# A change to a kernel

A Trainium2 kernel in raw Bass. Each change is traced through the code before it is run; then its result is given, and at the end why.

## The inputs

From the reference program:

~~~python
kernel_name = 'mk_conv_seq_d1_conv_nchw512_e7a863'
_drawn_inputs = setup_inputs
def setup_inputs(seed: int = 0):
    np.random.seed(seed)
    _w = jnp.asarray
    def _rec_inputs():
        import jax
        import jax.numpy as jnp
        _gk = jax.random.key(seed)
        x = -0.0001732 + 1 * jax.random.normal(jax.random.fold_in(_gk, 1), (4, 512, 48, 48), jnp.float32)
        return x
    x = _rec_inputs()
    def _L0_conv_setup():
        import jax, jax.numpy as jnp
        import numpy as np
        import math
        C = 512
        N_HEADS = 8
        N_GROUPS = 32
        EPS = 1e-05
        key = jax.random.key(seed)
        k1, k2, k3 = jax.random.split(key, 3)
        B, H, W = (4, 48, 48)
        x = jax.random.normal(k1, (B, C, H, W), dtype=jnp.float32)
        gn_w = jnp.ones((C,), jnp.float32)
        gn_b = jnp.zeros((C,), jnp.float32)
        qkv_w = jax.random.normal(k2, (3 * C, C), jnp.float32) * (1.0 / math.sqrt(C))
        qkv_b = jnp.zeros((3 * C,), jnp.float32)
        proj_w = jax.random.normal(k3, (C, C), jnp.float32) * (1.0 / math.sqrt(C))
        proj_b = jnp.zeros((C,), jnp.float32)
        return {'x': x, 'gn_w': gn_w, 'gn_b': gn_b, 'qkv_w': qkv_w, 'qkv_b': qkv_b, 'proj_w': proj_w, 'proj_b': proj_b}
    _L0_conv_all = _L0_conv_setup()
    _L0_conv_in = {k: v for k, v in _L0_conv_all.items() if k in ('gn_w', 'gn_b', 'qkv_w', 'qkv_b', 'proj_w', 'proj_b', )}
    del _L0_conv_all
    return {
        "x": x,
        "L0_conv_gn_w": _L0_conv_in["gn_w"],
        "L0_conv_gn_b": _L0_conv_in["gn_b"],
        "L0_conv_qkv_w": _L0_conv_in["qkv_w"],
        "L0_conv_qkv_b": _L0_conv_in["qkv_b"],
        "L0_conv_proj_w": _L0_conv_in["proj_w"],
        "L0_conv_proj_b": _L0_conv_in["proj_b"],
    }
def setup_inputs(seed=0):
    import zlib
    import numpy as np
    out = dict(_drawn_inputs(seed))
    spreads = {'L0_conv_gn_w': (1.0, 0.2),
     'L0_conv_gn_b': (0.0, 0.1),
     'L0_conv_qkv_b': (0.0, 0.1),
     'L0_conv_proj_b': (0.0, 0.1)}
    factors = {}
    for name, (base, spread) in spreads.items():
        noise = np.random.default_rng([zlib.crc32(name.encode()), seed]).standard_normal(out[name].shape)
        drawn = base * np.exp(spread * noise) if base else spread * noise
        out[name] = jnp.asarray(drawn.astype(out[name].dtype))
    for name, factor in factors.items():
        out[name] = (out[name] * factor).astype(out[name].dtype)
    return out
~~~

## The kernel

This version passes the check below. Parts that the changes do not touch are left out, as marked.

~~~python
import concourse.bass as bass
from concourse import mybir
from contextlib import ExitStack
def attention_block_program(nc, x, gn_w, gn_b, wqkv_t, bqk, bv, wproj_t, bproj, att, out):
    fp32 = mybir.dt.float32
    fp32r = mybir.dt.float32r
    ALU = mybir.AluOpType
    ACT = mybir.ActivationFunctionType
    AX = mybir.AxisListType
    B, C, T = x.shape
    H = 8
    D = C // H
    CT = C // 128
    GROUP = C // 32
    EPS = 1e-5
    SCALE = float(D) ** -0.5
    PAIRS = H // 2
    N = 384
    CH = T // N
    QT = N // 128
    KT = T // 128
    STEPS = KT * CH
    BSTEPS = PAIRS * STEPS
    GS = 2
    SLOTS = STEPS // GS
    BLOCKS = PAIRS * CH
    BLOCK_SLOTS = KT // GS
    ADDS = KT - 1
    VG = KT // 3
    RING = 8
    PRIMED = 1
    PJ = CH * CT
    XPARTS = 3
    XW = T // XPARTS
    XITEMS = CT * XPARTS
    PIECES = 4
    FIN_AFTER = 2
    AHEAD = KT + 6
    UNIT_KEYS = (256, 512)
    EARLY_Q = 2
    PROBS_PRIMED = AHEAD + 1
    INNER, LAST = range(2)
    PARTS = 4
    SPREAD = (((0, 0, 2), (1, 2, 4)), ((3, 0, 1), (4, 1, 2), (5, 2, 4)), ((6, 0, 1), (7, 1, 2), (8, 2, 4)))
    LAST_OWN_Q = (((0, 0, 2), (1, 2, 4)), ((3, 0, 2), (4, 2, 4)), ((5, 0, 2), (6, 2, 4)), ((7, 0, 2), (8, 2, 4)))
    LAST_RUNS = ((13, (1, 1, 2)), (16, (1, 1, 1, 1)),
                 *((r + d, n) for r in (21, 30, 39) for d, n in ((0, (1, 1, 2)), (3, (1, 1, 2)), (6, (2, 2)))),
                 *((r, (2, 2)) for r in (48, 50, 52)))
    STATS_AT, STATS_EVERY = 44, 2
    MEAN_SLOT, VAR_SLOT, COEF_SLOT = 38, 47, 49
    NORM_AT, NORM_EVERY = 18, 2
    COEF_AT = (PAIRS - 2) * SLOTS + COEF_SLOT
    SPLIT_AT = 43
    def kind_of(p):
        return LAST if p == PAIRS - 1 else INNER
    def batch_plan(more_batches):
        before, after = ([[] for _ in range(PAIRS * SLOTS)] for _ in range(2))
        def whole(at, s, key):
            at[s].append((key, 0, PARTS))
        for p in range(PAIRS):
            s0, kind = p * SLOTS, kind_of(p)
            own_q = [("q", p, c) for c in range(EARLY_Q, CH)]
            next_k = [("k", p + 1, c) for c in range(CH)]
            next_q = [("q", p + 1, c) for c in range(EARLY_Q)]
            next_v = [("v", p + 1, g) for g in range(VG)]
            if kind == INNER:
                for n, key in enumerate(own_q + next_k + next_q + next_v):
                    for s, a, b in SPREAD[n % 3]:
                        before[s0 + n // 3 * BLOCK_SLOTS + s].append((key, a, b))
            else:
                for key, parts in zip(own_q, LAST_OWN_Q):
                    for s, a, b in parts:
                        before[s0 + s].append((key, a, b))
                if more_batches:
                    for key, (s, parts) in zip(next_k + next_q + next_v, LAST_RUNS):
                        done = 0
                        for n in parts:
                            before[s0 + s].append((key, done, done + n))
                            s, done = s + 1, done + n
            if p == PAIRS - 2 and more_batches:
                whole(before, s0 + MEAN_SLOT, ("groupmean", PAIRS, 0))
                whole(before, s0 + VAR_SLOT, ("groupvar", PAIRS, 0))
            for j in range(CH):
                if (p, j) != (PAIRS - 1, CH - 1):
                    whole(after, s0 + BLOCK_SLOTS * (j + 1) + FIN_AFTER, ("finish", p, j))
        return before, after
    def completed(items):
        return [key for key, _, b in items if b == PARTS]
    PLANS = [batch_plan(True), batch_plan(False)]
    TAIL = ("finish", PAIRS - 1, CH - 1)
    def stream_uses(plan):
        before, after = plan
        keys = [k for i in range(PAIRS * SLOTS) for k in completed(before[i] + after[i])] + [TAIL]
        return {k: n for n, k in enumerate(keys)}
    USES = [stream_uses(plan) for plan in PLANS]
    def prep_numbers(keys):
        return {k: n for n, k in enumerate(k for k in keys if k[0] in "qk")}
    PREPS = [prep_numbers(uses) for uses in USES]
    FIRST_BANKS = 5
    def first_order():
        order = [("groupmean", 0, 0), ("groupvar", 0, 0), ("bias", 0, 0), ("k", 0, 0), ("q", 0, 0)]
        for kc in range(CH):
            if kc + 1 < CH:
                order.append(("k", 0, kc + 1))
            order.append(("aux", 0, kc))
            order.append(("v", 0, kc))
            order += [("aux", qt, kc) for qt in range(1, QT)]
        for c in range(1, EARLY_Q):
            order.append(("q", 0, c))
        return order + [("aux", u // CH, u % CH) for u in range(QT * CH, AHEAD)]
    FIRST = first_order()
    FIRST_USES = {k: (n % FIRST_BANKS, n // FIRST_BANKS)
                  for n, k in enumerate(k for k in FIRST if k[0] != "aux")}
    FIRST_PREPS = prep_numbers(FIRST_USES)
    FIRST_UNITS = [k for k in FIRST if k[0] == "aux"]
    def first_count(bank):
        return sum(1 for k, _ in FIRST_USES.values() if k == bank)
    def use(b, last, key):
        return 0, first_count(0) + len(USES[0]) * b + USES[last][key]
    def prep_number(b, last, key):
        return len(FIRST_PREPS) + len(PREPS[0]) * b + PREPS[last][key]
    def unit_at(s, last):
        u = s + AHEAD
        if last and u >= BSTEPS:
            return None
        return u // STEPS, u % STEPS // CH, u % CH
    neg_rows = nc.dram_tensor("neg_rows", (2 * QT, 128), fp32, kind="Internal").ap()
    def ends_block(unit):
        _, qt, kc = unit
        return kc == CH - 1 and qt % QT == QT - 1
    def block_of(unit):
        p, qt, _ = unit
        return p * CH + qt // QT
    with ExitStack() as ctx:
        def sb(name, shape, dt=fp32):
            return ctx.enter_context(nc.sbuf_tensor(name, shape, dt))
        def sem(name):
            return ctx.enter_context(nc.semaphore(name))
# ... lines 139 to 173 left out
        def cols(n):
            return small[:, CT * n:CT * (n + 1)]
        gw, gb, pb, bvs = cols(0), cols(1), cols(2), cols(3)
        next_a, next_b, res_a, res_b = cols(4), cols(5), cols(6), cols(7)
        dev, gmean, tmp, gvar, root, inv = cols(8), cols(9), cols(10), cols(11), cols(12), cols(13)
        def chunk(c):
            return slice(c * N, (c + 1) * N)
        def unit_keys(kc):
            start = kc // 2 * sum(UNIT_KEYS) + kc % 2 * UNIT_KEYS[0]
            return slice(start, start + UNIT_KEYS[kc % 2])
        def head(e):
            return slice(e * D, (e + 1) * D)
        def pair_bias(bias, p):
            return bias[:, p % PAIRS * 2:p % PAIRS * 2 + 1]
        def prob(s):
            return probs[:, s % RING * 2 * N:(s % RING + 1) * 2 * N]
        proj_sb = probs[:, 0:2 * CT * N].rearrange("p (o n) -> p o n", n=N)
        def xres(i):
            return probs[:, CT * N * (2 + i):CT * N * (3 + i)].rearrange("p (o n) -> p o n", n=N)
        def four(buf):
            return buf[:, 0:CT * N].rearrange("p (k n) -> p k n", n=N)
# ... lines 195 to 199 left out
        scores = ctx.enter_context(nc.psum_tensor("scores", [128, 2, 2, 512], fp32))
        oacc = ctx.enter_context(nc.psum_tensor("oacc", [128, 512], fp32))
        aux_banks = ctx.enter_context(nc.psum_tensor("aux_banks", [128, 2, 512], fp32))
        pool_bank = ctx.enter_context(nc.psum_tensor("pool_bank", [128, 512], fp32))
        def bank(u):
            k = u[0]
            return pool_bank[:, :] if k == 0 else scores[:, (k - 1) // 2, (k - 1) % 2, :]
# ... lines 207 to 219 left out
        dev_ready = sem("dev_ready")
        root_ready = sem("root_ready")
        coefs_ready = sem("coefs_ready")
        shift_ready = sem("shift_ready")
        res_coefs_ready = sem("res_coefs_ready")
        chain = sem("chain")
# ... lines 226 to 247 left out
        att_hi_ready = sem("att_hi_ready")
        att_lo_ready = sem("att_lo_ready")
        xres_in = [sem(f"xres_in{i}") for i in range(2)]
        proj_full = sem("proj_full")
        proj_saved = sem("proj_saved")
        out_ready = sem("out_ready")
        stored = [sem(f"stored{i}") for i in range(2)]
        block = ctx.enter_context(nc.Block())
        def first_batch(k):
            return k == 0
        def wait_full(engine, u):
            engine.wait_ge(bank_full[u[0]], u[1] + 1)
        def wait_free(engine, u):
            engine.wait_ge(bank_free[u[0]], u[1] + 1)
        def units_done(b, s):
            return AHEAD + BSTEPS * b + s + 1
        def fin_steps(j):
            t = GS * (BLOCK_SLOTS * (j + 1) + FIN_AFTER) + GS
            return [t + i for i in range(PIECES)]
        def pieces_at():
            at = {}
            for p in range(PAIRS):
                for j in range(CH):
                    if (p, j) != (PAIRS - 1, CH - 1):
                        for i, t in enumerate(fin_steps(j)):
                            at.setdefault(p * STEPS + t, []).append((p * CH + j, i))
            return at
        PIECES_AT = pieces_at()
        def put_at():
            return {p * STEPS + fin_steps(j)[-1]: p * CH + j for p in range(PAIRS) for j in range(CH)
                    if (p, j) != (PAIRS - 1, CH - 1)}
        PUT_AT = put_at()
        LAST_S0 = (PAIRS - 1) * STEPS
        STATS_S0 = (PAIRS - 2) * STEPS
        STATS_STEPS = {STATS_S0 + STATS_AT + STATS_EVERY * n: n for n in range(XITEMS)}
        NORM_STEPS = {LAST_S0 + NORM_AT + NORM_EVERY * n: n for n in range(XITEMS)}
        @block.sync
        def _(sp):
            def load_weights(dst, p, col, signal):
                for i in range(2):
                    src = wqkv_t.rearrange("(k c) h n -> c k h n", c=128)[:, :, bass.ds(2 * p + i, 1), col:col + D]
                    sp.dma_start(dst[:, :, head(i)], src.rearrange("c k h n -> c k (h n)")).then_inc(signal, 16)
            def load_x(b, m):
                if m < XITEMS:
                    i, part = m // XPARTS, m % XPARTS
                else:
                    part, i = (m - XITEMS) // CT, (m - XITEMS) % CT
                buf = m % XPARTS
                sp.dma_start(xtile[:, buf, :], x[bass.ds(b, 1), i * 128:(i + 1) * 128, part * XW:(part + 1) * XW]
                             .rearrange("b c t -> (b c) t")).then_inc(x_in[buf], 16)
            def send_max(n, blk):
# ... lines 299 to 308 left out
            def put_block(b, blk):
                p, j = blk // CH, blk % CH
                sp.wait_ge(o_normed, PRIMED + BLOCKS * b + blk + 1)
                sp.dma_start(att[p, :, chunk(j)], o_norm[:, :]).then_inc(att_out, 16)
            def stream(b, last):
                before, _ = PLANS[last]
                nb = b + 1
                for s in range(BSTEPS):
                    p, t = s // STEPS, s % STEPS
                    kind = kind_of(p)
                    if s == STATS_S0 and not last:
                        sp.wait_ge(xn_ready, XITEMS * (b + 1))
                        for m in range(XPARTS):
                            load_x(nb, m)
                    if s in STATS_STEPS and not last:
                        n = STATS_STEPS[s]
                        sp.wait_ge(stats_taken, XITEMS * (b + 1) + n + 1)
                        load_x(nb, n + XPARTS)
                    if s in NORM_STEPS and not last and NORM_STEPS[s] + XPARTS < XITEMS:
                        n = NORM_STEPS[s]
                        sp.wait_ge(xn_ready, XITEMS * (b + 1) + n + 1)
                        load_x(nb, XITEMS + n + XPARTS)
                    unit = unit_at(s, last)
                    if unit is not None and ends_block(unit):
                        blk = block_of(unit)
                        send_max(BLOCKS * b + blk, blk)
                    if s in PUT_AT:
                        blk = PUT_AT[s]
                        put_block(b, blk)
                        if blk == BLOCKS - 4:
                            sp.wait_ge(xn_ready, XITEMS * (b + 1 if last else b + 2))
                            sp.wait_ge(att_out, PRIMED + 16 * (BLOCKS * b + blk + 1))
                            load_att(b, 0)
                            load_att(b, 1)
                        elif blk == BLOCKS - 2:
                            sp.wait_ge(att_out, PRIMED + 16 * (BLOCKS * b + blk + 1))
                            load_next_att(b, 0)
                    if s % GS < GS - 1:
                        continue
                    for key in completed(before[s // GS]):
                        if key == ("q", p, CH - 1) and not (last and p == PAIRS - 1):
                            wait_full(sp, use(b, last, key))
                            load_weights(wq, (p + 1) % PAIRS, 0, wq_in)
                        elif key == ("k", p + 1, CH - 1) and not (last and p >= PAIRS - 2):
                            wait_full(sp, use(b, last, key))
                            load_weights(wk, (p + 2) % PAIRS, D, wk_in)
                        elif key == ("v", p + 1, VG - 1) and not (last and p >= PAIRS - 2):
                            wait_full(sp, use(b, last, key))
                            load_weights(wv, (p + 2) % PAIRS, 2 * D, wv_in)
            def load_att(b, tc):
                i = tc % 2
                sp.dma_start(att_raw[i], att[:, :, chunk(tc)].rearrange("k c t -> c k t")).then_inc(att_back[i], 16)
            def load_next_att(b, tc):
                sp.wait_ge(att_lo_ready, CT * (CH * b + tc + 1))
                load_att(b, tc + 2)
            def chan(ap, b, tc):
                return ap[bass.ds(b, 1), :, chunk(tc)].rearrange("b (k c) t -> c (b k) t", c=128)
            def projection(b):
                sp.wait_ge(pv_done, PRIMED + BSTEPS * (b + 1))
                sp.wait_ge(added, PRIMED + ADDS * BLOCKS * (b + 1))
                for tc in range(2):
                    sp.dma_start(xres(tc), chan(x, b, tc)).then_inc(xres_in[tc], 16)
                for tc in range(CH):
                    i = tc % 2
                    if tc == 2:
                        sp.wait_ge(att_out, PRIMED + 16 * BLOCKS * (b + 1))
                    if tc + 3 < CH:
                        load_next_att(b, tc + 1)
                    if tc == 0:
                        put_block(b, BLOCKS - 1)
                    sp.wait_ge(out_ready, PRIMED + PJ * b + CT * (tc + 1))
                    sp.dma_start(chan(out, b, tc), xres(i)).then_inc(stored[i], 16)
                    if tc + 2 < CH:
                        sp.wait_ge(stored[i], PRIMED + 16 * (CH // 2 * b + tc // 2 + 1))
                        sp.dma_start(xres(i), chan(x, b, tc + 2)).then_inc(xres_in[i], 16)
            for s in (att_out, stored[0], stored[1]):
                sp.sem_inc(s, PRIMED)
            for i in range(CT):
                sp.dma_start(xn[:, i, :], x[0, i * 128:(i + 1) * 128, :]).then_inc(x0_in[i], 16)
            load_weights(wk, 0, D, wk_in)
            load_weights(wq, 0, 0, wq_in)
            for dst, src in ((gw, gn_w), (gb, gn_b), (pb, bproj), (bvs, bv)):
                sp.dma_start(dst, src).then_inc(consts_in, 16)
            for dst, r in ((bias_q, 0), (bias_k, D)):
                for e in range(2):
                    sp.dma_start(dst[head(e), 0:H - e], bqk[r:r + D, e:H]).then_inc(consts_in, 16)
            load_weights(wv, 0, 2 * D, wv_in)
# ... lines 396 to 402 left out
            def batch(b, last):
                stream(b, last)
                projection(b)
            for b in range(B):
                batch(b, b == B - 1)
            for i in range(2):
                sp.wait_ge(stored[i], PRIMED + 16 * (CH // 2) * B)
            sp.wait_ge(att_out, PRIMED + 16 * BLOCKS * B)
            for par in range(2):
                sp.wait_ge(seeds_in[par], 16 * BLOCKS // 2 * B)
            for signal in (wq_in, wk_in, wv_in):
                sp.wait_ge(signal, 32 * PAIRS * B)
        @block.tensor
        def _(pe):
            mm = nc.tensor.matmul
            def bank_for(u):
                if u[1] > 0:
                    pe.wait_ge(bank_free[u[0]], u[1])
                return bank(u)
            def filled(ins, u):
                ins.then_inc(bank_full[u[0]], 1)
            def prep(w, c, u, since=0, until=PARTS):
                to = bank(u) if since else bank_for(u)
                for k in range(CT * since // PARTS, CT * until // PARTS):
                    for e in range(2):
                        last = mm(to[head(e), 0:N], w[:, k, head(e)], xn[:, k, chunk(c)],
                                  start=(k == 0), stop=(k == CT - 1))
                if until == PARTS:
                    filled(last, u)
            def v_group(vg, u, since=0, until=PARTS):
                to = bank(u) if since else bank_for(u)
                for n in range(3 * CT * since // PARTS, 3 * CT * until // PARTS):
                    i, k = n // CT, n % CT
                    for half in range(2):
                        t0 = (3 * vg + i) * 128 + half * D
                        last = mm(to[head(half), i * 128:(i + 1) * 128], xn[:, k, t0:t0 + D],
                                  wv[:, k, :], start=(k == 0), stop=(k == CT - 1))
                if until == PARTS:
                    filled(last, u)
            def max_unit(n, p, qt, kc):
                if n > 0:
                    pe.wait_ge(aux_done, n)
                for e in range(2):
                    last = mm(aux_banks[:, e, 0:UNIT_KEYS[kc % 2]], q_hi[head(e), qt * 128:(qt + 1) * 128],
                              k_hi[p % 2][head(e), unit_keys(kc)], start=True, stop=True)
                last.then_inc(aux_full, 1)
            def group_mean(k, u):
                pe.wait_ge(stats_done, CT * (k + 1))
                filled(mm(bank_for(u)[:, 0:CT], groups[:, :], meanvar[:, :, 0], start=True, stop=True), u)
            def group_var(k, u):
                pe.wait_ge(dev_ready, k + 1)
                filled(mm(bank_for(u)[:, 0:CT], groups[:, :], tmp, start=True, stop=True), u)
            def finish(b, blk, u):
                pe.wait_ge(added, PRIMED + ADDS * (BLOCKS * b + blk + 1))
                to = bank_for(u)
                for e in range(2):
                    last = mm(to[head(e), 0:N], ones[:, :], denom[:, blk % 2, e * N:(e + 1) * N],
                              start=True, stop=True)
                filled(last, u)
# ... lines 462 to 472 left out
            def open_banks():
                for slot in range(2):
                    for e in range(2):
                        last = mm(scores[:, slot, e, 0:N], k_hi[0][head(e), 0:128], q_hi[head(e), chunk(0)],
                                  start=True, stop=True)
                last.then_inc(banks_opened, 1)
            def make_pv(s, b, last):
                p, t = s // STEPS, s % STEPS
                kt = t % KT
                if t == 0 and p > 0:
                    wait_free(pe, use(b, last, ("v", p, VG - 1)))
                pe.wait_ge(probs_ready, PROBS_PRIMED + BSTEPS * b + s + 1)
                if kt == 0:
                    pe.wait_ge(o_saved, PRIMED + BLOCKS * b + p * CH + t // KT)
                for e in range(2):
                    ins = mm(oacc[head(e), 0:N], vals[p % 2][:, kt, head(e)],
                             prob(s)[:, e * N:(e + 1) * N], start=(kt == 0), stop=(kt == KT - 1))
                ins.then_inc(pv_done, 1)
            def unit_of_step(s, b, last):
                unit = unit_at(s, last)
                if unit is None:
                    return
                p, qt, kc = unit
                if kc == 0 and qt % QT == 0:
                    if qt == 0:
                        wait_free(pe, use(b, last, ("k", p, CH - 1)))
                    wait_free(pe, use(b, last, ("q", p, qt // QT)))
                max_unit(AHEAD + BSTEPS * b + s, p, qt, kc)
            def behind(key, since, until, b, last):
                kind, p, i = key
                u = use(b, last, key)
                pairs = PAIRS * b + p
                if kind == "q":
                    if since == 0:
                        pe.wait_ge(wq_in, 32 * (pairs + 1))
                    prep(wq, i, u, since, until)
                elif kind == "k":
                    if since == 0:
                        pe.wait_ge(wk_in, 32 * (pairs + 1))
                    if p == PAIRS and i % 2 == 0:
                        pe.wait_ge(xn_ready, XITEMS * (b + 1) + CT * (i // 2 + 1))
                    prep(wk, i, u, since, until)
                elif kind == "v":
                    if since == 0:
                        pe.wait_ge(wv_in, 32 * (pairs + 1))
                    v_group(i, u, since, until)
                elif kind == "finish":
                    finish(b, p * CH + i, u)
                elif kind == "groupmean":
                    group_mean(b + 1, u)
                else:
                    group_var(b + 1, u)
            def stream(b, last):
                before, after = PLANS[last]
                pe.wait_ge(proj_saved, PRIMED + PJ * b)
                for i in range(PAIRS * SLOTS):
                    first, second = GS * i, GS * i + 1
                    unit_of_step(first, b, last)
                    make_scores(first, b)
                    make_scores(second, b)
                    unit_of_step(second, b, last)
                    for key, since, until in before[i]:
                        behind(key, since, until, b, last)
                    if i:
                        make_pv(first - 2, b, last)
                        make_pv(first - 1, b, last)
                    for key, since, until in after[i]:
                        behind(key, since, until, b, last)
                make_pv(BSTEPS - 2, b, last)
                make_pv(BSTEPS - 1, b, last)
            def projection(b, last):
                pe.wait_ge(wproj_lo_ready, 1)
                for tc in range(CH):
                    i = tc % 2
                    if tc == 1:
                        finish(b, BLOCKS - 1, use(b, last, TAIL))
                        if not last:
                            wait_free(pe, use(b, last, ("v", PAIRS, VG - 1)))
                    for low in range(2):
                        pe.wait_ge(att_lo_ready if low else att_hi_ready, CT * (CH * b + tc + 1))
                        products = ([(wproj_hi, att_lo[i])] if low
                                    else [(wproj_hi, att_hi[i]), (wproj_lo, att_hi[i])])
                        for ot in range(CT):
                            n = tc * CT + ot
                            if not low and n >= 4:
                                pe.wait_ge(proj_saved, PRIMED + PJ * b + n - 3)
                            for w, a in products:
                                for k in range(CT):
                                    ins = mm(scores[:, n // 2 % 2, n % 2, 0:N], w[:, k, ot * 128:(ot + 1) * 128],
                                             a[:, k, :], start=(not low and w is wproj_hi and k == 0),
                                             stop=(low == 1 and k == CT - 1))
                            if low:
                                ins.then_inc(proj_full, 1)
# ... lines 566 to 568 left out
            for key in FIRST:
                kind, i, j = key
                u = FIRST_USES.get(key)
                if kind == "groupmean":
                    group_mean(0, u)
                elif kind == "groupvar":
                    group_var(0, u)
                elif kind == "bias":
                    pe.wait_ge(wproj_in, 16)
                    pe.wait_ge(consts_in, 128)
                    to = bank_for(u)
                    for ot in range(CT):
                        for k in range(CT):
                            last = mm(to[:, ot:ot + 1], wproj_full[:, k, ot * 128:(ot + 1) * 128], bvs[:, k:k + 1],
                                      start=(k == 0), stop=(k == CT - 1))
                    filled(last, u)
                elif kind in ("q", "k"):
                    pe.wait_ge(wq_in if kind == "q" else wk_in, 32)
                    pe.wait_ge(xn_ready, CT * (j // 2 + 1))
                    prep(wq if kind == "q" else wk, j, u)
# ... lines 589 to 602 left out
            def batch(b, last):
                stream(b, last)
                projection(b, last)
# ... lines 606 to 608 left out
        def _(act):
            a = nc.scalar.activation
            def high_part(dst, c, bias, u):
                wait_full(act, u)
                a(dst[:, chunk(c)], bank(u)[:, 0:N], ACT.Identity, bias=bias).then_inc(hi_ready, 1)
            def v_group(dst, vg, u):
                wait_full(act, u)
                a(dst[:, 3 * vg:3 * vg + 3, :], bank(u)[:, 0:3 * 128].rearrange("p (t c) -> p t c", c=128),
                  ACT.Copy).then_inc(bank_free[u[0]], 1)
            def sqrt(u):
                wait_free(act, u)
                a(root, gvar, ACT.Sqrt).then_inc(root_ready, 1)
            def normalize(n, k):
                part, i = n // CT, n % CT
                to = xn[:, i, part * XW:(part + 1) * XW]
                tile = to
                if not first_batch(k):
                    tile = xtile[:, n % XPARTS, :]
                    act.wait_ge(x_in[n % XPARTS], 16 * (2 * CT * (k - 1) + (XITEMS + n) // XPARTS + 1))
                act.wait_ge(coefs_ready, k + 1)
                a(to, tile, ACT.Identity, scale=next_a[:, i:i + 1], bias=next_b[:, i:i + 1]).then_inc(xn_ready, 1)
            def save_o(b, blk):
                act.wait_ge(pv_done, PRIMED + BSTEPS * b + KT * (blk + 1))
                act.wait_ge(o_normed, PRIMED + BLOCKS * b + blk)
                a(o_raw[:, :], oacc[:, 0:N], ACT.Copy).then_inc(o_saved, 1)
            def att_high(b, tc, rows=slice(0, CT)):
                i = tc % 2
                act.wait_ge(att_back[i], 16 * (CH // 2 * b + tc // 2 + 1))
                a(att_hi[i][:, rows, :], att_raw[i][:, rows, :], ACT.Copy)\
                    .then_inc(att_hi_ready, rows.stop - rows.start)
            def exponentials(s, b):
                if s == 0:
                    act.wait_ge(out_ready, PRIMED + PJ * b)
                if s == RING // 2:
                    for i in range(2):
                        act.wait_ge(stored[i], PRIMED + 16 * (CH // 2) * b)
                if s >= RING:
                    gone = s - RING
                    act.wait_ge(pv_done, PRIMED + BSTEPS * b + gone + 1)
                    act.wait_ge(added, PRIMED + ADDS * (BLOCKS * b + gone // KT) + max(1, gone % KT))
                act.wait_ge(scores_full, BSTEPS * b + s + 1)
                a(prob(s).rearrange("p (h n) -> p h n", n=N), scores[:, s % 2, :, 0:N], ACT.Exp,
                  scale=SCALE).then_inc(probs_ready, 1)
            def seed(s, b, since=None):
                blk = s // KT
                if s % KT < 2:
                    act.wait_ge(seeds_in[blk % 2], 16 * (BLOCKS // 2 * b + blk // 2 + 1))
                if s < 2:
                    act.wait_ge(banks_opened, 1)
                    act.wait_ge(proj_saved, since)
                else:
                    act.wait_ge(probs_ready, PROBS_PRIMED + BSTEPS * b + s - 1)
                a(scores[:, s % 2, :, 0:N], seeds[blk % 2][:, :].rearrange("p (e n) -> p e n", n=N),
                  ACT.Copy).then_inc(seeded, 1)
            def behind(key, b, last):
                kind, p, i = key
                u = use(b, last, key)
                if kind == "q":
                    high_part(q_hi, i, pair_bias(bias_q, p), u)
                elif kind == "k":
                    high_part(k_hi[p % 2], i, pair_bias(bias_k, p), u)
                elif kind == "v":
                    v_group(vals[p % 2], i, u)
                elif kind == "groupvar":
                    sqrt(u)
            def stream(b, last):
                before, after = PLANS[last]
                for i in range(PAIRS * SLOTS):
                    for s in range(GS * i, GS * i + GS):
                        exponentials(s, b)
                    for s in range(GS * i + 2, min(GS * i + 4, BSTEPS)):
                        seed(s, b)
                    for key in completed(before[i]):
                        behind(key, b, last)
                    if i and i % BLOCK_SLOTS == 0:
                        save_o(b, i // BLOCK_SLOTS - 1)
                    for key in completed(after[i]):
                        behind(key, b, last)
                    for s in range(GS * i, GS * i + GS):
                        if s in NORM_STEPS and not last:
                            if NORM_STEPS[s] == 0:
                                wait_full(act, use(b, last, ("q", PAIRS - 1, CH - 1)))
                            normalize(NORM_STEPS[s], b + 1)
                    n = i - (PAIRS - 1) * SLOTS - SPLIT_AT
                    if 0 <= n < CT:
                        att_high(b, 0, slice(n, n + 1))
                save_o(b, BLOCKS - 1)
            def projection(b, last):
                att_high(b, 1)
                act.wait_ge(res_coefs_ready, b + 1)
                for n in range(PJ):
                    act.wait_ge(proj_full, PJ * b + n + 1)
                    if n >= 8:
                        act.wait_ge(out_ready, PRIMED + PJ * b + n - 7)
                    else:
                        act.wait_ge(added, PRIMED + ADDS * BLOCKS * (b + 1) - (RING - 1 - n // 2))
                    a(proj_sb[:, n % 8, :], scores[:, n // 2 % 2, n % 2, 0:N], ACT.Identity,
                      bias=res_b[:, n % CT:n % CT + 1]).then_inc(proj_saved, 1)
                    if n % CT == CT - 1 and n // CT + 2 < CH:
                        att_high(b, n // CT + 2)
                    if n == PJ - 3 and not last:
                        seed(0, b + 1, PRIMED + PJ * b + n + 1)
                    if n == PJ - 1 and not last:
                        seed(1, b + 1, PRIMED + PJ * b + n + 1)
# ... lines 713 to 730 left out
            def batch(b, last):
                a(warm[:, :], ones[:, 0:1], ACT.Exp)
                stream(b, last)
                projection(b, last)
# ... lines 735 to 740 left out
        def _(dve):
            v = nc.vector
            NORM_LINKS = 7
            def low_part(hi, lo, c, bias, u, n):
                dve.wait_ge(hi_ready, n + 1)
                v.scalar_tensor_tensor(lo[:, chunk(c)], bank(u)[:, 0:N], bias, hi[:, chunk(c)].bitcast(fp32),
                                       ALU.add, ALU.subtract).then_inc(bank_free[u[0]], 1)
            def unit_max(n, qt, kc, rows_negated):
                dve.wait_ge(aux_full, n + 1)
                if kc == 0 and qt % QT == 0 and rows_negated is not None:
                    dve.wait_ge(neg_ready, rows_negated)
                v.tensor_reduce(maxima[:, :, qt, kc], aux_banks[:, :, 0:UNIT_KEYS[kc % 2]], AX.X, ALU.max)\
                    .then_inc(aux_done, 1)
            def negate_max(j, n, sent):
# ... lines 755 to 758 left out
                if sent is None:
                    dve.wait_ge(negated, 1)
                else:
                    dve.wait_ge(negated, sent + 1)
                    dve.wait_ge(neg_out, 64 * sent)
                v.transpose(neg_cols[:, :], neg_max[:, :]).then_inc(neg_ready, 1)
            def take_stats(n, k):
                i, part = n // XPARTS, n % XPARTS
                if first_batch(k):
                    tile = xn[:, i, part * XW:(part + 1) * XW]
                    if part == 0:
                        dve.wait_ge(x0_in[i], 16)
                else:
                    tile = xtile[:, part, :]
                    dve.wait_ge(x_in[part], 16 * (2 * CT * (k - 1) + i + 1))
                if part == 0 and (i or not first_batch(k)):
                    dve.wait_ge(stats_done, CT * k + i)
                for c in range(2):
                    last = v.bn_stats(stats[:, 2 * part + c, :], tile[:, c * N:(c + 1) * N])
                last.then_inc(stats_taken, 1)
                if part == XPARTS - 1:
                    dve.wait_ge(stats_taken, XPARTS * (CT * k + i + 1))
                    v.memset(spare[:, :], 0.0)
                    v.bn_aggr(meanvar[:, i, :], stats[:, :, :]).then_inc(stats_done, 1)
            def link(ins, n):
                ins.then_inc(chain, 1)
                dve.wait_ge(chain, n)
            def deviations(k, u):
                at = NORM_LINKS * k
                wait_full(dve, u)
                if not first_batch(k):
                    dve.wait_ge(coefs_ready, k)
                v.tensor_tensor(dev, meanvar[:, :, 0], bank(u)[:, 0:CT], ALU.subtract)
                v.tensor_copy(gmean, bank(u)[:, 0:CT]).then_inc(bank_free[u[0]], 1)
                wait_free(dve, u)
                link(v.tensor_tensor(inv, dev, dev, ALU.mult), at + 1)
                v.tensor_tensor(tmp, inv, meanvar[:, :, 1], ALU.add).then_inc(dev_ready, 1)
            def group_variance(u):
                wait_full(dve, u)
                v.tensor_scalar_add(gvar, bank(u)[:, 0:CT], EPS).then_inc(bank_free[u[0]], 1)
            def coefs(k):
                at = NORM_LINKS * k + 1
                dve.wait_ge(root_ready, k + 1)
                dve.wait_ge(dev_ready, k + 1)
                link(v.reciprocal(inv, root), at + 1)
                link(v.tensor_tensor(tmp, inv, inv, ALU.mult), at + 2)
                link(v.tensor_tensor(tmp, tmp, gvar, ALU.mult), at + 3)
                link(v.tensor_scalar(tmp, tmp, -0.5, 1.5, ALU.mult, ALU.add), at + 4)
                link(v.tensor_tensor(inv, inv, tmp, ALU.mult), at + 5)
                if not first_batch(k):
                    dve.wait_ge(res_coefs_ready, k)
                v.tensor_tensor(next_a, inv, gw, ALU.mult).then_inc(chain, 1)
                dve.wait_ge(chain, at + 6)
                v.tensor_tensor(tmp, gmean, next_a, ALU.mult).then_inc(shift_ready, 1)
                dve.wait_ge(shift_ready, k + 1)
                v.tensor_tensor(next_b, gb, tmp, ALU.subtract).then_inc(coefs_ready, 1)
            def take_recip(b, blk, u, piece):
                n = BLOCKS * b + blk
                if piece == 0:
                    wait_full(dve, u)
                    dve.wait_ge(cols_ready, PRIMED + n)
                    v.transpose(turned[:, :], bank(u)[:, 0:N]).then_inc(bank_free[u[0]], 1)
                elif piece == 1:
                    wait_free(dve, u)
                    dve.wait_ge(recip_ready, PRIMED + n)
                    v.reciprocal(recip_cols[:, :], turned[:, :].rearrange("p (c r) -> p c r", r=32)[:, :, 0])\
                        .then_inc(cols_ready, 1)
                elif piece == 2:
                    dve.wait_ge(cols_ready, PRIMED + n + 1)
                    dve.wait_ge(o_normed, PRIMED + n)
                    v.transpose(recip[:, :].rearrange("p (c r) -> p c r", r=32),
                                recip_cols[:, :].rearrange("p (c o) -> p c o", o=1)
                                .broadcast_to([128, N // 32, 32])).then_inc(recip_ready, 1)
                else:
                    dve.wait_ge(recip_ready, PRIMED + n + 1)
                    dve.wait_ge(o_saved, PRIMED + n + 1)
                    dve.wait_ge(att_out, PRIMED + 16 * n)
                    v.tensor_tensor(o_norm[:, :], o_raw[:, :], recip[:, :], ALU.mult).then_inc(o_normed, 1)
            def att_low(b, tc, rows=slice(0, CT)):
                i = tc % 2
                dve.wait_ge(att_hi_ready, CT * (CH * b + tc) + rows.stop)
                v.tensor_tensor(att_lo[i][:, rows, :], att_raw[i][:, rows, :], att_hi[i][:, rows, :].bitcast(fp32),
                                ALU.subtract).then_inc(att_lo_ready, rows.stop - rows.start)
            def unit_of_step(s, b, last):
                unit = unit_at(s, last)
                if unit is None:
                    return
                p, qt, kc = unit
                rows = CH * (PAIRS * b + p) + qt // QT
                unit_max(AHEAD + BSTEPS * b + s, qt, kc, rows)
                if ends_block(unit):
                    negate_max(qt // QT, units_done(b, s), rows)
            def behind(key, b, last):
                kind, p, i = key
                u = use(b, last, key)
                if kind == "q":
                    low_part(q_hi, q_lo, i, pair_bias(bias_q, p), u, prep_number(b, last, key))
                elif kind == "k":
                    low_part(k_hi[p % 2], k_lo[p % 2], i, pair_bias(bias_k, p), u,
                             prep_number(b, last, key))
                elif kind == "groupmean":
                    deviations(b + 1, u)
                elif kind == "groupvar":
                    group_variance(u)
            def low_parts(items):
                return [key for key in completed(items) if key[0] in "qk"]
            def stream(b, last):
                before, _ = PLANS[last]
                for i in range(PAIRS * SLOTS + 1):
                    for s in range(GS * i, min(GS * i + GS, BSTEPS)):
                        unit_of_step(s, b, last)
                        if s % GS == 0 and i:
                            for key in low_parts(before[i - 1]):
                                behind(key, b, last)
                        for blk, piece in PIECES_AT.get(s, ()):
                            take_recip(b, blk, use(b, last, ("finish", blk // CH, blk % CH)), piece)
                        if s in STATS_STEPS and not last:
                            take_stats(STATS_STEPS[s], b + 1)
                    if i == PAIRS * SLOTS:
                        for key in low_parts(before[i - 1]):
                            behind(key, b, last)
                    else:
                        for key in completed(before[i]):
                            if key[0] not in "qk":
                                behind(key, b, last)
                    if i == COEF_AT and not last:
                        coefs(b + 1)
                    n = i - (PAIRS - 1) * SLOTS - SPLIT_AT - 1
                    if 0 <= n < CT:
                        att_low(b, 0, slice(n, n + 1))
            def projection(b, last):
                att_low(b, 1)
                for piece in range(PIECES):
                    take_recip(b, BLOCKS - 1, use(b, last, TAIL), piece)
                for n in range(PJ):
                    tc, ot = n // CT, n % CT
                    i = tc % 2
                    if ot == 0 and 0 < tc < CH - 1:
                        att_low(b, tc + 1)
                    if ot == 0:
                        dve.wait_ge(xres_in[i], 16 * (CH // 2 * b + tc // 2 + 1))
                    dve.wait_ge(proj_saved, PRIMED + PJ * b + n + 1)
                    tile = xres(i)[:, ot, :]
                    v.scalar_tensor_tensor(tile, tile, res_a[:, ot:ot + 1], proj_sb[:, n % 8, :],
                                           ALU.mult, ALU.add).then_inc(out_ready, 1)
            for s in (o_normed, out_ready, cols_ready, recip_ready):
                dve.sem_inc(s, PRIMED)
            v.memset(ones[:, :], 1.0).then_inc(consts_made, 1)
            v.memset(neg_max[:, :], 0.0).then_inc(consts_made, 1)
            for n in range(XITEMS):
                take_stats(n, 0)
            deviations(0, FIRST_USES["groupmean", 0, 0])
            group_variance(FIRST_USES["groupvar", 0, 0])
            dve.wait_ge(consts_in, 128)
            coefs(0)
            u = FIRST_USES["bias", 0, 0]
            wait_full(dve, u)
            v.tensor_tensor(pb, pb, bank(u)[:, 0:CT], ALU.add).then_inc(bank_free[u[0]], 1)
            units = 0
            for kind, i, j in FIRST:
                u = FIRST_USES.get((kind, i, j))
                if kind == "q":
                    low_part(q_hi, q_lo, j, pair_bias(bias_q, 0), u, FIRST_PREPS[kind, i, j])
                elif kind == "k":
                    low_part(k_hi[0], k_lo[0], j, pair_bias(bias_k, 0), u, FIRST_PREPS[kind, i, j])
                elif kind == "aux":
                    unit_max(units, i, j, None)
                    units += 1
                    if units == QT * CH:
                        negate_max(0, units, None)
            dve.wait_ge(wproj_hi_ready, 1)
            v.tensor_tensor(wproj_lo[:, :, :], wproj_full, wproj_hi[:, :, :].bitcast(fp32),
                            ALU.subtract).then_inc(wproj_lo_ready, 1)
            def batch(b, last):
                dve.wait_ge(coefs_ready, b + 1)
                dve.wait_ge(out_ready, PRIMED + PJ * b)
                dve.wait_ge(proj_saved, PRIMED + PJ * b)
                wait_free(dve, FIRST_USES["bias", 0, 0])
                v.tensor_copy(res_a, next_a)
                v.tensor_tensor(res_b, next_b, pb, ALU.add).then_inc(res_coefs_ready, 1)
                stream(b, last)
                projection(b, last)
# ... lines 941 to 943 left out
        def _(pool):
            gp = nc.gpsimd
            def add(s, b):
                kt, blk = s % KT, s // KT
                if kt == 0:
# ... lines 949 to 951 left out
                if kt == 1:
                    if blk >= 2:
                        pool.wait_ge(o_normed, PRIMED + BLOCKS * b + blk - 1)
                    gp.tensor_tensor(acc, prob(s - 1), prob(s), ALU.add).then_inc(added, 1)
                else:
                    pool.wait_ge(added, PRIMED + ADDS * (BLOCKS * b + blk) + kt - 1)
                    gp.tensor_tensor(acc, acc, prob(s), ALU.add).then_inc(added, 1)
            pool.sem_inc(added, PRIMED)
            gp.memset(groups[:, :], 1.0 / GROUP).then_inc(masks_filled, 1)
# ... lines 961 to 969 left out
            def batch(b):
                pool.wait_ge(o_normed, PRIMED + BLOCKS * b)
                for s in range(BSTEPS):
                    add(s, b)
            for b in range(B):
                batch(b)
def kernel(**inputs):
# ... lines 977 to 981 left out
    B, C, HH, WW = x.shape
    H, CT = 8, C // 128
    D = C // H
    bqkv = np.asarray(inputs["L0_conv_qkv_b"]).reshape(H, 3 * D)
    def columns(v):
        return np.ascontiguousarray(np.asarray(v).reshape(CT, 128).T)
# ... lines 988 to 999 left out
    aps = {n: nc.dram_tensor(n, v.shape, mybir.dt.from_np(v.dtype), kind="ExternalInput").ap()
           for n, v in arrays.items()}
    att = nc.dram_tensor("att", (CT, 128, HH * WW), fp32, kind="Internal").ap()
    out = nc.dram_tensor("out", (B, C, HH * WW), fp32, kind="ExternalOutput").ap()
# ... lines 1004 to 1007 left out
~~~

## The check

Each version is built for the chip and then run in the instruction-level simulator with its race detector on. The run must end, and the outputs must be finite and agree with the reference within bounds. A version can fail by a data race, a semaphore race, a deadlock, NaN or inf, wrong values, a read of memory that it has not written, or a refusal by the build. The simulator fills memory that was never written with NaN and refuses most reads of bytes that still belong to an earlier tile.

## Change 1, to the kernel above

~~~diff
--- before.py
+++ after.py
@@ -43,13 +43,16 @@
     PARTS = 4
     SPREAD = (((0, 0, 2), (1, 2, 4)), ((3, 0, 1), (4, 1, 2), (5, 2, 4)), ((6, 0, 1), (7, 1, 2), (8, 2, 4)))
     LAST_OWN_Q = (((0, 0, 2), (1, 2, 4)), ((3, 0, 2), (4, 2, 4)), ((5, 0, 2), (6, 2, 4)), ((7, 0, 2), (8, 2, 4)))
+    FINAL_OWN_Q = (((0, 0, 2), (1, 2, 4)), ((4, 0, 1), (6, 1, 2), (8, 2, 3), (10, 3, 4)),
+                   ((12, 0, 1), (14, 1, 2), (16, 2, 3), (18, 3, 4)), ((21, 0, 1), (23, 1, 2), (25, 2, 3), (27, 3, 4)))
     LAST_RUNS = ((13, (1, 1, 2)), (16, (1, 1, 1, 1)),
                  *((r + d, n) for r in (21, 30, 39) for d, n in ((0, (1, 1, 2)), (3, (1, 1, 2)), (6, (2, 2)))),
                  *((r, (2, 2)) for r in (48, 50, 52)))
-    STATS_AT, STATS_EVERY = 44, 2
-    MEAN_SLOT, VAR_SLOT, COEF_SLOT = 38, 47, 49
+    STATS_AT, STATS_EVERY = 30, 2
+    MEAN_SLOT, VAR_SLOT, COEF_SLOT = 29, 38, 41
+    COEF_PARTS = 8
     NORM_AT, NORM_EVERY = 18, 2
-    COEF_AT = (PAIRS - 2) * SLOTS + COEF_SLOT
+    COEF_SLOTS = [(PAIRS - 2) * SLOTS + COEF_SLOT + n for n in range(COEF_PARTS)]
     SPLIT_AT = 43
     def kind_of(p):
         return LAST if p == PAIRS - 1 else INNER
@@ -68,7 +71,7 @@
                     for s, a, b in SPREAD[n % 3]:
                         before[s0 + n // 3 * BLOCK_SLOTS + s].append((key, a, b))
             else:
-                for key, parts in zip(own_q, LAST_OWN_Q):
+                for key, parts in zip(own_q, LAST_OWN_Q if more_batches else FINAL_OWN_Q):
                     for s, a, b in parts:
                         before[s0 + s].append((key, a, b))
                 if more_batches:
@@ -263,7 +266,7 @@
             return AHEAD + BSTEPS * b + s + 1
         def fin_steps(j):
             t = GS * (BLOCK_SLOTS * (j + 1) + FIN_AFTER) + GS
-            return [t + i for i in range(PIECES)]
+            return [t, t + 1, t + 2, t + 4]
         def pieces_at():
             at = {}
             for p in range(PAIRS):
@@ -374,7 +377,7 @@
                         sp.wait_ge(att_out, PRIMED + 16 * BLOCKS * (b + 1))
                     if tc + 3 < CH:
                         load_next_att(b, tc + 1)
-                    if tc == 0:
+                    if tc == 1:
                         put_block(b, BLOCKS - 1)
                     sp.wait_ge(out_ready, PRIMED + PJ * b + CT * (tc + 1))
                     sp.dma_start(chan(out, b, tc), xres(i)).then_inc(stored[i], 16)
@@ -524,7 +527,6 @@
                     group_var(b + 1, u)
             def stream(b, last):
                 before, after = PLANS[last]
-                pe.wait_ge(proj_saved, PRIMED + PJ * b)
                 for i in range(PAIRS * SLOTS):
                     first, second = GS * i, GS * i + 1
                     unit_of_step(first, b, last)
@@ -544,7 +546,7 @@
                 pe.wait_ge(wproj_lo_ready, 1)
                 for tc in range(CH):
                     i = tc % 2
-                    if tc == 1:
+                    if tc == 2:
                         finish(b, BLOCKS - 1, use(b, last, TAIL))
                         if not last:
                             wait_free(pe, use(b, last, ("v", PAIRS, VG - 1)))
@@ -796,22 +798,31 @@
             def group_variance(u):
                 wait_full(dve, u)
                 v.tensor_scalar_add(gvar, bank(u)[:, 0:CT], EPS).then_inc(bank_free[u[0]], 1)
-            def coefs(k):
+            def coefs(k, part):
                 at = NORM_LINKS * k + 1
-                dve.wait_ge(root_ready, k + 1)
-                dve.wait_ge(dev_ready, k + 1)
-                link(v.reciprocal(inv, root), at + 1)
-                link(v.tensor_tensor(tmp, inv, inv, ALU.mult), at + 2)
-                link(v.tensor_tensor(tmp, tmp, gvar, ALU.mult), at + 3)
-                link(v.tensor_scalar(tmp, tmp, -0.5, 1.5, ALU.mult, ALU.add), at + 4)
-                link(v.tensor_tensor(inv, inv, tmp, ALU.mult), at + 5)
-                if not first_batch(k):
-                    dve.wait_ge(res_coefs_ready, k)
-                v.tensor_tensor(next_a, inv, gw, ALU.mult).then_inc(chain, 1)
-                dve.wait_ge(chain, at + 6)
-                v.tensor_tensor(tmp, gmean, next_a, ALU.mult).then_inc(shift_ready, 1)
-                dve.wait_ge(shift_ready, k + 1)
-                v.tensor_tensor(next_b, gb, tmp, ALU.subtract).then_inc(coefs_ready, 1)
+                if 0 < part < COEF_PARTS - 1:
+                    dve.wait_ge(chain, at + part)
+                if part == 0:
+                    dve.wait_ge(root_ready, k + 1)
+                    dve.wait_ge(dev_ready, k + 1)
+                    v.reciprocal(inv, root).then_inc(chain, 1)
+                elif part == 1:
+                    v.tensor_tensor(tmp, inv, inv, ALU.mult).then_inc(chain, 1)
+                elif part == 2:
+                    v.tensor_tensor(tmp, tmp, gvar, ALU.mult).then_inc(chain, 1)
+                elif part == 3:
+                    v.tensor_scalar(tmp, tmp, -0.5, 1.5, ALU.mult, ALU.add).then_inc(chain, 1)
+                elif part == 4:
+                    v.tensor_tensor(inv, inv, tmp, ALU.mult).then_inc(chain, 1)
+                elif part == 5:
+                    if not first_batch(k):
+                        dve.wait_ge(res_coefs_ready, k)
+                    v.tensor_tensor(next_a, inv, gw, ALU.mult).then_inc(chain, 1)
+                elif part == 6:
+                    v.tensor_tensor(tmp, gmean, next_a, ALU.mult).then_inc(shift_ready, 1)
+                else:
+                    dve.wait_ge(shift_ready, k + 1)
+                    v.tensor_tensor(next_b, gb, tmp, ALU.subtract).then_inc(coefs_ready, 1)
             def take_recip(b, blk, u, piece):
                 n = BLOCKS * b + blk
                 if piece == 0:
@@ -881,18 +892,19 @@
                         for key in completed(before[i]):
                             if key[0] not in "qk":
                                 behind(key, b, last)
-                    if i == COEF_AT and not last:
-                        coefs(b + 1)
+                    if i in COEF_SLOTS and not last:
+                        coefs(b + 1, COEF_SLOTS.index(i))
                     n = i - (PAIRS - 1) * SLOTS - SPLIT_AT - 1
                     if 0 <= n < CT:
                         att_low(b, 0, slice(n, n + 1))
             def projection(b, last):
                 att_low(b, 1)
-                for piece in range(PIECES):
-                    take_recip(b, BLOCKS - 1, use(b, last, TAIL), piece)
                 for n in range(PJ):
                     tc, ot = n // CT, n % CT
                     i = tc % 2
+                    if (tc, ot) == (2, 0):
+                        for piece in range(PIECES):
+                            take_recip(b, BLOCKS - 1, use(b, last, TAIL), piece)
                     if ot == 0 and 0 < tc < CH - 1:
                         att_low(b, tc + 1)
                     if ot == 0:
@@ -910,7 +922,8 @@
             deviations(0, FIRST_USES["groupmean", 0, 0])
             group_variance(FIRST_USES["groupvar", 0, 0])
             dve.wait_ge(consts_in, 128)
-            coefs(0)
+            for part in range(COEF_PARTS):
+                coefs(0, part)
             u = FIRST_USES["bias", 0, 0]
             wait_full(dve, u)
             v.tensor_tensor(pb, pb, bank(u)[:, 0:CT], ALU.add).then_inc(bank_free[u[0]], 1)
~~~

### Trace

1. Hunks, in order.
 - `FINAL_OWN_Q`: places the last pair's q pieces when no batch follows (bank 0).
 - `STATS_AT` 44 to 30; `MEAN_SLOT`, `VAR_SLOT`, `COEF_SLOT` to 29, 38, 41; `COEF_SLOTS` is eight slots.
 - `batch_plan`: selects `FINAL_OWN_Q` by `more_batches`.
 - `fin_steps`: last piece from t+3 to t+4 (`o_normed`, `PUT_AT`).
 - SP projection: `put_block(b, BLOCKS - 1)` from tc 0 to tc 1.
 - PE stream: `pe.wait_ge(proj_saved, PRIMED + PJ * b)` removed.
 - PE projection: TAIL `finish` from tc 1 to tc 2.
 - DVE: `coefs` cut into 8 parts (`chain`, `shift_ready`, `coefs_ready`); loop calls; TAIL `take_recip` moved to n=8; first batch loops over the parts.

2. Sizes: T=2304, CH=6, QT=3, KT=18, STEPS=108, BSTEPS=432, SLOTS=54, BLOCKS=24, AHEAD=24, PJ=24, XITEMS=12, VG=6.

3. Do q pieces collide with another group in bank 0? `own_q` is c=2..5. q2 fills slots 0-1, q3 slots 4-10, q4 slots 12-18, q5 slots 21-27. `finish` sits at 9(j+1)+2: the previous pair's at slot 2, then 11, 20, 29, 38, 47. No finish falls inside a run. The last batch has no k or v there. The Trainium skill's PSUM page warns that a second `first_mm` clears the first group's bits; none intervenes. Each part covers k from CT*since//4, so one k per quarter, and `start=(k == 0)` occurs once per half.

4. Is each q chunk ready in time? Chunk c is first used by unit 18c, at s=18c-24: 12, 30, 48, 66, or slots 6, 15, 24, 33. Completion slots are 1, 10, 18, 27, and DVE runs `low_parts(before[i - 1])` one slot later. PE's `wait_free(pe, use(b, last, ("q", p, qt // QT)))` at slot 15 needs DVE only through slot 11. There is no cycle. `wq` is not reloaded, by `not (last and p == PAIRS - 1)`. `USES[1]` and `PREPS[1]` are rebuilt from the same plan, so counts agree on PE, ACT and DVE.

5. Statistics steps are 216+30+2n: 246 to 268, pair slots 15 to 26. `groupmean` at slot 29 waits `stats_done, CT * (k + 1)`, fed by DVE three slots earlier. SP loads items 0-2 at step 216, then item n+3 after `stats_taken` n; n=11 loads item 14 into buffer 2, after item 11 of that buffer was measured. At step 262 (t=46) SP waits for stats n=8 before its put. DVE does piece 3 first there, which waits only on `att_out` for earlier blocks, already put at t=28. That closes the SP/DVE question.

6. Bank 0 for the mean and variance: INNER `SPREAD` offsets are 0,1 / 3,4,5 / 6,7,8. Slots 29=27+2 and 38=36+2 fall on free offset 2. `after` puts `finish` in the same slots. PE's finish then waits `bank_free`, released by `deviations`, which DVE runs at the end of its slot 29, needing only units 58 and 59 that PE issued earlier. Closed by `bank_for`.

7. The coefficient chain. `deviations` brings `chain` to 7k+1. Part 0 raises it to 7k+2; part 1 waits at+1 = 7k+2; part 5 waits 7k+6 and raises to 7k+7; part 6 waits at+6 = 7k+7; part 7 waits `shift_ready`. Total 7 per k, equal to `NORM_LINKS`. The Vector page of the Trainium skill warns that DRAIN does not protect a same-engine read; every dependent read here has its own wait.
 Could an operation between slots 41 and 48 overwrite `inv` or `tmp`? Only `deviations` and `coefs` write them, and the former is at slot 29. Part 1's overwrite of `tmp` follows PE's read through `bank_full`, gvar, `bank_free`, `root_ready`. The last part, slot 48 of pair 2, precedes normalisation at step 342. `deviations` of the next k waits `coefs_ready, k`. In the first batch, eight consecutive calls reproduce the old order.

8. Piece steps are 24, 25, 26, 28 for j=0 and 114, 115, 116, 118 for j=5, the latter at t=10 of the next pair. `put_at` uses `fin_steps(j)[-1]`, so SP follows. `save_o` for block j+1 is at step 18j+36 and waits `o_normed` produced at 18j+28. Block 22 is put at step 424; `load_next_att(b, 0)` needs `att_low` rows from slots 44-47, steps 412-418, before it.

9. The moved tail: a deadlock? SP at tc 0 issues chunk 3's load, stores chunk 0, refills xres 0. At tc 1 it issues chunk 4's load after `att_low(b, 2)` (DVE n=4), then waits `o_normed` for block 23. DVE reaches n=8 after n=4..7, which need `xres_in[1]` (already loaded) and `proj_saved` up to 8. ACT's n=7 needs `proj_full` 8; PE's tc 1 needs attention chunk 1 only. ACT's `att_high(b, 3)` after n=7 waits the load SP issued at tc 0. PE then issues `finish` at tc 2 ahead of its own matmuls; it needs `added` and bank 0 free. DVE's four pieces need `o_saved`, set before ACT's projection. SP then puts, and at tc 2 waits `att_out` for 24 blocks before chunk 5 loads. Every link points backwards.

10. Tail reuse: `denom` for block 23 is protected by Pool's `pool.wait_ge(o_normed, PRIMED + BLOCKS * b)` at the next batch. `o_raw` is protected by `save_o`'s `o_normed` wait. The moved `wait_free` on v still precedes the next batch's first `make_pv`.

11. Removed `proj_saved` wait: what guarded the score banks? PE would now reach `unit_of_step(0)` early; it writes `aux_banks`, guarded by `aux_done`. The q prep writes `pool_bank`, guarded by `bank_for`. `make_scores` is partly left out, so its own wait cannot be quoted. The printed ACT side: `seed(0, b + 1, PRIMED + PJ * b + n + 1)` at n=21 copies into slot 0, last read by n=20,21; seed 1 follows n=23 into slot 1, last read by n=22,23. Scores accumulated onto a seed must follow `seeded`, and any such wait also orders PE behind ACT's projection reads. Slot 0 matmuls alongside ACT reads of slot 1 touch different banks. DVE still waits `proj_saved` at batch start, and ACT's `exponentials(0)` waits `out_ready`.

12. Weighing: no certain fault found. The riskiest access is the early score matmul of the next batch; the seeds' `act.wait_ge(proj_saved, since)` closes it provided `make_scores` waits for its seed. The tail move follows as next riskiest, closed by `put_block`'s `o_normed` wait and the tc 2 `att_out` wait. The forecast is a pass.

Verdict before the run: it passes the check (chance of passing: 86 in 100).

### Result

The version passed the check. It also gave the right result on a Trainium2 chip.

## Why change 1 passed

A near version deadlocked:

~~~text
DeadlockException: Deadlock detected!
simulate(): machine quiescent with 45 timeline(s) still parked — deadlock:
  core 0 I-1367: parked on SemWait { wait: SyncWait { sync_type: semaphore, id: 152, ant_name: Some("o_normed"), wait_mode: sem_ge_imm, wait_value: Some(91), wait_reg: None }, receive_overhead_ns: 0 }
  core 0 I-28614: parked on SemWait { wait: SyncWait { sync_type: semaphore, id: 130, ant_name: Some("bank_free0"), wait_mode: sem_ge_imm, wait_value: Some(370), wait_reg: None }, receive_overhead_ns: 29 }
[cut]
~~~

From that version to this one:

~~~diff
--- before.py
+++ after.py
@@ -44,5 +44,5 @@
     SPREAD = (((0, 0, 2), (1, 2, 4)), ((3, 0, 1), (4, 1, 2), (5, 2, 4)), ((6, 0, 1), (7, 1, 2), (8, 2, 4)))
     LAST_OWN_Q = (((0, 0, 2), (1, 2, 4)), ((3, 0, 2), (4, 2, 4)), ((5, 0, 2), (6, 2, 4)), ((7, 0, 2), (8, 2, 4)))
-    FINAL_OWN_Q = (((0, 0, 1), (1, 1, 2), (3, 2, 3), (4, 3, 4)), ((5, 0, 1), (6, 1, 2), (7, 2, 3), (8, 3, 4)),
+    FINAL_OWN_Q = (((0, 0, 2), (1, 2, 4)), ((4, 0, 1), (6, 1, 2), (8, 2, 3), (10, 3, 4)),
                    ((12, 0, 1), (14, 1, 2), (16, 2, 3), (18, 3, 4)), ((21, 0, 1), (23, 1, 2), (25, 2, 3), (27, 3, 4)))
     LAST_RUNS = ((13, (1, 1, 2)), (16, (1, 1, 1, 1)),
~~~

The version holds because each run of q pieces in the last pair of the final batch finishes before the next `finish` uses bank 0. `use` numbers the uses of that bank in order of completion, while `bank_for` waits when the first piece is issued. The rule comes from the code: no use with a lower number may start later on PE's queue than one with a higher number.

The near version ran q2 over pair slots 0, 1, 3 and 4, and `("finish", 2, 5)` falls at slot 2. Before the final batch there are 4 + 3·98 = 298 uses. Pairs 0 to 2 add 54 preparations and 17 finishes before the last pair, so this `finish` became use 369 and q2 use 370. At slot 0, `pe.wait_ge(bank_free[u[0]], u[1])` therefore asked for 370, which needs the release of a `finish` behind it on the same queue. The message shows `bank_free0` at 370. `o_normed` at 91 = 1 + 72 + 17 + 1 means that block 17, the block of that `finish`, was never normalised.

Here `((0, 0, 2), (1, 2, 4))` ends q2 at slot 1. It becomes 369 and `finish` 370, so both issue in numbered order. The other runs, 4-10, 12-18 and 21-27, avoid 11, 20 and 29.

The trace in hindsight. The forecast was right. Step 3 decided it: "No finish falls inside a run" is true and is the condition that the near version broke. It tied that condition to `first_mm` clearing bits, though, and not to the order of bank numbers against `bank_for`.

Step 5 is false in "waits only on `att_out`": piece 3 also waits `recip_ready` and `o_saved`. Step 6 is false in "needing only units 58 and 59": at that slot DVE also runs `low_part` for `("k", 3, 5)`, completed at slot 28, which waits `hi_ready`. Step 9's "needs attention chunk 1 only" leaves out `proj_saved`, which PE also waits for at tc 1, for the first four saves of that projection. None of these changes its step's conclusion.

Step 11 rested on the left-out `make_scores`; the pass settles that doubt for the simulator, and the right result on the chip agrees for that run.

To carry over. When pieces of work that share a bank are spread over more slots and uses are numbered by completion, check that no other use of that bank falls between a run's first and last piece, because the first piece waits for every lower-numbered use.
